# A change to a kernel

A Trainium2 kernel in raw Bass. Each change is traced through the code before it is run; then its result is given, and at the end why.

## The inputs

The reference program's inputs, by name, type and shape:

~~~text
L0_attn_x: float32 [1, 2048, 128]
L0_attn_w_qkv: float32 [128, 384]
L0_attn_w_o: float32 [128, 128]
L0_attn_log_scale: float32 [16]
L0_ffn_w1: float32 [512, 128]
L0_ffn_b1: float32 [512]
L0_ffn_w2: float32 [128, 512]
L0_ffn_b2: float32 [128]
L1_attn_W_q: float32 [128, 128]
L1_attn_W_k: float32 [128, 128]
L1_attn_W_v: float32 [128, 128]
L1_attn_W_o: float32 [128, 128]
L1_ffn_w_gate: int32 [384, 128]
L1_ffn_w_up: int32 [384, 128]
L1_ffn_w_down: int32 [128, 384]
~~~

## The kernel

This version passes the check below. Parts that the changes do not touch are left out, as marked.

~~~python
from contextlib import ExitStack
import numpy as np
import concourse.bass as bass
from concourse import mybir
FP32, BF16, I32 = mybir.dt.float32, mybir.dt.bfloat16, mybir.dt.int32
ALU = mybir.AluOpType
ACT = mybir.ActivationFunctionType
AX = mybir.AxisListType
P = 128
T, D = 2048, 128
H, DH = 16, 8
NT = T // P
BLK = 512
TPB = BLK // P
NB = T // BLK
TPU = 2
NU = NT // TPU
HG = 4
NG = H // HG
ROWS = 64
MROW = 48
VW = 32
HID0, HID1 = 512, 384
C0, C1 = HID0 // P, HID1 // P
EPS = 1e-5
SCALE = float(DH) ** -0.5
NEG = -1e30
FIRST = [sum(TPB * (q + 1) for q in range(b)) for b in range(NB + 1)]
STEPS = FIRST[NB]
LEAD = 20
HEAD = STEPS - LEAD
LAG = 2
NSLOT = 16
S_BANKS, E_BANKS, O_BANK, X_BANK = 0, 4, 6, 7
AT_BANKS, WO_BANKS = (0, 1, 2, 4), (3, 3, 3, 5)
TURNING = (4, 5, 7)
def block_of(step):
    return max(b for b in range(NB) if FIRST[b] <= step)
def rope_frequencies():
    gamma = np.asarray((14.134725142, 21.022039639, 25.01085758, 30.424876126), np.float32)
    inv0 = np.float32(1.0) / (gamma / gamma[0])
    inv1 = np.float32(10000.0) ** (np.float32(-2.0) * np.arange(DH // 2, dtype=np.float32) / np.float32(DH))
    return [float(v) for v in inv0], [float(v) for v in inv1.astype(np.float32)]
def wait(eng, sem, value):
    eng.wait_ge(sem, value)
    eng.sem_inc(wait.passed, 1)
class Chain:
    def __init__(self, eng, sem):
        self.eng, self.sem, self.n = eng, sem, 0
    def __call__(self, ins):
        self.n += 1
        ins.then_inc(self.sem, 1)
        self.eng.wait_ge(self.sem, self.n)
    def mark(self, ins):
        self.n += 1
        ins.then_inc(self.sem, 1)
        return self.n
def build(nc, x_in, w_qkv, w_o0, log_scale, w1, b1, w2, b2, w_q, w_k, w_v, w_o1, w_gate, w_up, w_down, out):
    ctx = ExitStack()
    with ctx:
        def sb(name, shape, dt):
            return ctx.enter_context(nc.sbuf_tensor(name, shape, dt))
        def sem(name):
            return ctx.enter_context(nc.semaphore(name))
        X = sb("x_res", [P, NT, D], FP32)
        XN = sb("x_norm", [P, NT, D], FP32)
        ATT = XN
        VX = sb("v_all", [P, NT, H, DH + 1], FP32)
        QKA = sb("q_and_k_all", [P, 2, H // 2, T], BF16)
        QA, KA = QKA[:, 0], QKA[:, 1]
# ... lines 71 to 73 left out
        VG = sb("v_group", [P, NT, HG, VW], FP32)
        WORK = sb("work", [P, 11264], FP32)
        SIN = sb("sin", [P, 2, NT, H * DH // 2], FP32)
        COS = sb("cos", [P, 2, NT, H * DH // 2], FP32)
        WQKV = sb("w_qkv_sb", [P, 2, 3 * D], FP32)
        WO = sb("w_o_sb", [P, 2, D], FP32)
        W1T = sb("w1_t", [P, HID0], FP32)
        W2T = sb("w2_t", [P, C0, D], FP32)
        WGT = sb("w_gate_t", [P, HID1], FP32)
        WUT = sb("w_up_t", [P, HID1], FP32)
        WDT = sb("w_down_t", [P, C1, D], FP32)
        B1 = sb("b1_sb", [P, C0], FP32)
        B2 = sb("b2_sb", [P, D], FP32)
        IDF = sb("ident_f", [P, P], FP32)
        IDB = sb("ident_b", [P, P], BF16)
        CM = sb("causal_b", [P, P], BF16)
        STAT = sb("ln_stat", [P, NT, 6], FP32)
        MV = sb("ln_mv", [P, NT, 2], FP32)
        VAR = sb("ln_var", [P, NT], FP32)
        ROOT = sb("ln_root", [P, NT], FP32)
        RSTD = sb("ln_rstd", [P, NT], FP32)
        MX = sb("max_parts", [P, NB, TPB, HG], FP32)
        NM = sb("neg_max", [P, TPB * HG], FP32)
        NR = sb("neg_max_rest", [P, 2, TPB * HG], FP32)
        MP = sb("neg_max_bf", [P, TPB, HG, 3], BF16)
        MT = sb("neg_max_rows", [HG * 3, 2, BLK], BF16)
        RD = sb("o_recip", [P, TPB, HG], FP32)
        PS = ctx.enter_context(nc.psum_tensor("ps", [P, 8, 512], FP32))
        def bank(n):
            return PS[:, n, :]
        def bank_bf(n):
            return PS[:, n, :].bitcast(BF16)
        def work(at, n):
            return WORK[:, at:at + n]
        PR = WORK[:, 0:NSLOT * BLK].rearrange("p (s n) -> p s n", s=NSLOT)
        OT = work(NSLOT * BLK, BLK)
# ... lines 110 to 113 left out
        wait.passed = sem("waits_passed")
# ... lines 115 to 122 left out
        POSI = sb("positions_i", [P, NT], I32)
        POSF = sb("positions_f", [P, NT], FP32)
        TH0 = sb("angles_unscaled", [P, NT, DH // 2], FP32)
        ESC = sb("exp_log_scale", [P, H], FP32)
        AL = sb("mean_abs", [P, 2, C0], FP32)
        SG1, SG2 = SIN[:, 1].rearrange("p i m -> p (i m)")[:, 0:512], COS[:, 1].rearrange("p i m -> p (i m)")[:, 0:512]
        WI = [w.rearrange("p (c n) -> p c n", c=C1) for w in (WGT[:, :], WUT[:, :])] + [WDT[:, :, :]]
        TURNED = [[WQKV[:, 1, n * P:(n + 1) * P] for n in range(3)] + [WO[:, 1, :]],
# ... lines 131 to 147 left out
        def load_biases(act):
            act.dma_start(ESC[:, :], log_scale.rearrange("(a n) -> a n", a=1).broadcast_to([P, H])).then_inc(ld_b, 16)
            act.wait_ge(ld_b, 16)
            act.activation(ESC[:, :], ESC[:, :], ACT.Exp).then_inc(scale_ready, 1)
            act.dma_start(B1[:, :], b1.rearrange("(c p) -> p c", p=P), allow_slow_non_contiguous=True).then_inc(ld_b, 16)
            act.dma_start(B2[:, :], b2.rearrange("(a n) -> a n", a=1).broadcast_to([P, D])).then_inc(ld_b, 16)
        def constants(pool):
            pool.iota(POSI[:, :], pattern=[[P, NT]], base=0, channel_multiplier=1).then_inc(pool_chain, 1)
            for m in (IDF, IDB, CM):
                pool.memset(m[:, :], 0.0).then_inc(pool_chain, 1)
            pool.wait_ge(pool_chain, 4)
            for m in (IDF, IDB):
                pool.affine_select(out=m[:, :], in_=m[:, :], compare_op=ALU.not_equal, fill=1.0,
                                   base=0, pattern=[[-1, P]], channel_multiplier=1).then_inc(ident_ready, 1)
            pool.affine_select(out=CM[:, :], in_=CM[:, :], compare_op=ALU.is_ge, fill=NEG,
                               base=0, pattern=[[-1, P]], channel_multiplier=1).then_inc(ident_ready, 1)
        def angles(eng, link, layer):
# ... lines 165 to 173 left out
            if layer == 0:
                eng.wait_ge(scale_ready, 1)
                e = ESC[:, :].unsqueeze(1).unsqueeze(3).broadcast_to([P, NT, H, DH // 2])
                link(eng.tensor_tensor(th4, t0, e, ALU.mult))
            else:
                link(eng.tensor_copy(th4, t0))
            magic = 1.5 * 2.0 ** 23
            link(eng.tensor_scalar(k, th, float(1 / (2 * np.pi)), magic, ALU.mult, ALU.add))
            eng.tensor_scalar(k, k, magic, None, ALU.subtract).then_inc(turns_ready, 1)
        def reduce_angles(dve, link, layer):
            th, k = (v[:, layer].rearrange("p i m -> p (i m)") for v in (SIN, COS))
            dve.wait_ge(turns_ready, layer + 1)
            c1 = 6.28125
            c2 = float(np.float32(np.round((2 * np.pi - c1) * 2 ** 21) / 2 ** 21))
            c3 = float(np.float32(2 * np.pi - c1 - c2))
            for c in (c1, c2, c3):
                link(dve.scalar_tensor_tensor(out=th, in0=k, scalar=-c, in1=th, op0=ALU.mult, op1=ALU.add))
            dve.tensor_scalar(th, th, 3.1415925, -3.1415925, ALU.min, ALU.max).then_inc(theta_ready, 1)
        def sines(act, layer):
            th, k = (v[:, layer].rearrange("p i m -> p (i m)") for v in (SIN, COS))
            act.wait_ge(theta_ready, layer + 1)
            act.activation(k, th, ACT.Sin, scale=0.5).then_inc(sin_ready, 1)
            act.activation(th, th, ACT.Sin).then_inc(sin_ready, 1)
        def cosines(eng, link, layer):
            k = COS[:, layer].rearrange("p i m -> p (i m)")
            eng.wait_ge(sin_ready, 2 * layer + 2)
            link(eng.tensor_tensor(k, k, k, ALU.mult))
            eng.tensor_scalar(k, k, -2.0, 1.0, ALU.mult, ALU.add).then_inc(tables, 1)
        def prepare_weights(dve, link):
# ... lines 203 to 205 left out
            for n, (s, red) in enumerate(((W1T[:, :].rearrange("p (c n) -> p c n", c=C0), P),
# ... lines 207 to 210 left out
                g2 = SG2.rearrange("p (c n) -> p c n", c=c)
                link(dve.tensor_reduce(al, s, AX.X, ALU.add, apply_absolute_value=True))
                link(dve.tensor_scalar(al, al, 1.0 / red, None, ALU.mult))
                link(dve.tensor_scalar(g1, s, 0.0, None, ALU.is_gt))
# ... lines 215 to 220 left out
        def turn_weights(pe, n):
            pe.wait_ge(ld_w, 16 * 10)
            if n >= 1:
                pe.wait_ge(raw_ready, 1)
            if n >= 4:
                pe.wait_ge(w_kept, n - 3)
            for c, src in enumerate(TURNED[n]):
                last = pe.transpose(PS[:, n % 4, c * P:(c + 1) * P], src, IDF[:, :])
            last.then_inc(w_turned, 1)
        def keep_weights(dve, n):
            dve.wait_ge(w_turned, n + 1)
            if n == 0:
                dve.tensor_copy(WQKV[:, 1, :], PS[:, 0, 0:3 * D])
                dve.tensor_copy(WO[:, 1, :], PS[:, 0, 3 * D:4 * D]).then_inc(w_kept, 1)
            else:
                dst = (W1T[:, :], W2T[:, :, :].rearrange("p c n -> p (c n)"), WGT[:, :], WUT[:, :],
                       WDT[:, :, :].rearrange("p c n -> p (c n)"))[n - 1]
                dve.tensor_copy(dst, PS[:, n % 4, 0:dst.shape[1]]).then_inc(w_kept, 1)
        def row_statistics(dve, link, blocks, var_ready, loaded=None):
            ts = slice(TPB * blocks[0], TPB * (blocks[-1] + 1))
            for b in blocks:
                if loaded:
                    dve.wait_ge(loaded[b], 16)
                for i in range(TPB * b, TPB * (b + 1)):
                    n = link.mark(dve.bn_stats(STAT[:, i, :], X[:, i, :]))
            dve.wait_ge(link.sem, n)
            for i in range(ts.start, ts.stop):
                m = link.mark(dve.bn_aggr(MV[:, i, :], STAT[:, i, :]))
            dve.wait_ge(link.sem, m)
            dve.tensor_scalar(VAR[:, ts], MV[:, ts, 1], EPS, None, ALU.add).then_inc(var_ready, 1)
        def root(act, n, blocks, var_ready, root_ready):
            ts = slice(TPB * blocks[0], TPB * (blocks[-1] + 1))
            act.wait_ge(var_ready, n)
            act.activation(ROOT[:, ts], VAR[:, ts], ACT.Sqrt).then_inc(root_ready, 1)
        def invert_roots(dve, link, n, blocks, root_ready):
            ts = slice(TPB * blocks[0], TPB * (blocks[-1] + 1))
            dve.wait_ge(root_ready, n)
            link(dve.reciprocal(RSTD[:, ts], ROOT[:, ts]))
            link(dve.tensor_tensor(ROOT[:, ts], RSTD[:, ts], RSTD[:, ts], ALU.mult))
            link(dve.tensor_tensor(ROOT[:, ts], ROOT[:, ts], VAR[:, ts], ALU.mult))
            link(dve.tensor_scalar(ROOT[:, ts], ROOT[:, ts], -0.5, 1.5, ALU.mult, ALU.add))
            link(dve.tensor_tensor(RSTD[:, ts], RSTD[:, ts], ROOT[:, ts], ALU.mult))
        def normalise_rows(dve, b):
            for i in range(TPB * b, TPB * (b + 1)):
                last = dve.tensor_scalar(XN[:, i, :], X[:, i, :], MV[:, i, 0:1], RSTD[:, i:i + 1],
                                         ALU.subtract, ALU.mult)
            return last
        def attention(layer):
            L = f"l{layer}_"
            p1_loaded = [sem(f"{L}max_operands{b}") for b in range(NB)]
            p2_loaded = [sem(f"{L}operands{b}") for b in range(NB)]
            m_written = [sem(f"{L}max_rows{b}") for b in range(NB)]
            v_loaded = sem(L + "v_group")
            s_full, s_read = sem(L + "scores_full"), sem(L + "scores_read")
            nm_ready, nm_chain, mp_ready = sem(L + "neg_max"), sem(L + "split_chain"), sem(L + "max_split")
            m_turned, m_kept = sem(L + "max_turned"), sem(L + "max_kept")
            e_full, e_done, masked = sem(L + "exp_in"), sem(L + "exp_done"), sem(L + "masked")
            pv_done, o_kept, o_turned = sem(L + "pv_done"), sem(L + "o_kept"), sem(L + "o_turned")
            recip, o_ready, normed = sem(L + "recip"), normalised[layer], att_normed[layer]
            turned, kept = sem(L + "xn_turned"), sem(L + "xn_kept")
            qkv_ready, qk_kept, v_kept = sem(L + "qkv_ready"), sem(L + "qk_kept"), sem(L + "v_kept")
            chain, rotated, rest1, rest2 = sem(L + "op_chain"), sem(L + "rotated"), sem(L + "rest1"), sem(L + "rest2")
            high, mid, low, doubled = sem(L + "high"), sem(L + "mid"), sem(L + "low"), sem(L + "doubled")
            edge, stacked, stored = sem(L + "edge"), sem(L + "stacked"), sem(L + "stacks_stored")
            QK = work(0, NU * 512).rearrange("p (u t a n) -> p u t a n", u=NU, t=TPU, a=2)
            ROT = [work(4096 + 512 * n, 512) for n in range(2)]
            tmp = [work(5120 + 256 * n, 256).rearrange("p (a t m) -> p t a m", t=TPU, a=2) for n in range(4)]
            R1, R2 = work(6144, 512), work(6656, 512)
            ASM = [work(7168 + 2048 * n, 2048).bitcast(BF16).rearrange("p (a t h c) -> p a t h c", t=TPU, a=2, h=H)
                   for n in range(2)]
            XNV = VG[:, :, :, :].rearrange("p i j c -> p (i j c)")
            def rows_of(v):
                return v.rearrange("p (r d) -> p r d", d=DH)
            def asm_rows(u, n):
                return ASM[u % 2].rearrange("p a t h c -> p (a t h) c")[:, :, DH * n:DH * (n + 1)]
            def part(u, a, n):
                return ASM[u % 2][:, a].rearrange("p t h c -> p (t h) c")[:, :, DH * n:DH * (n + 1)]
            def words(u, a):
                return ASM[u % 2][:, a].rearrange("p t h c -> p (t h) c").bitcast(I32)\
                    .rearrange("p r (n w) -> p r n w", w=DH // 2)
            BESIDE = {2: range(0, 1), 3: range(1, 3), 4: range(3, 4), 5: range(4, 6), 6: range(6, 8), 7: range(8, 12)}
            BEHIND = range(12, LEAD)
            M_END = {FIRST[b + 1] - 1: b for b in range(NB)}
            PREPARE = 22
            TURN_WEIGHTS = {23: (0,), 28: (1, 2, 3), 29: (4, 5)}
            TURN_ATT, PROJECT_ATT = {31: 0, 33: 1, 35: 2}, {32: 0, 34: 1, 36: 2}
            M_TURN, O_TURN, O_KEEP = 2, 4, 2
            def max_step(t):
                b = block_of(t)
                c, q = divmod(t - FIRST[b], TPB)
                return b, c, q, (BLK if c < b else P * (q + 1))
            def exp_step(s):
                b = block_of(s)
                kt = s - FIRST[b]
                return b, kt, P * max(0, kt - TPB * b)
            def beside(g, s, nxt):
                return (g, s + LEAD) if s < HEAD else (nxt, s - HEAD) if nxt is not None else None
            def maxima_ended(g, s, nxt, ago):
                t = s + LEAD - ago
                who, t = (g, t) if t < STEPS else (nxt, t - STEPS)
                return (who, M_END[t]) if t in M_END and who is not None else None
            def block_ended(g, s, prev, ago):
                t = s - ago
                who, t = (g, t) if t >= 0 else (prev, t + STEPS)
                return (who, M_END[t]) if t in M_END and who is not None else None
            def drive(eng, step):
                for s in range(HEAD):
                    step(0, s, None, None)
                with eng.Fori(0, NG - 1) as g:
                    for s in range(HEAD, STEPS):
                        step(g, s, None, g + 1)
                    for s in range(HEAD):
                        step(g + 1, s, g, None)
                for s in range(HEAD, STEPS):
                    step(NG - 1, s, None, None)
            def wait_for(eng, sem, value):
                if not (isinstance(value, int) and value <= 0):
                    if eng.engine in (mybir.EngineType.Pool, mybir.EngineType.SP):
                        wait(eng, sem, value)
                    else:
                        eng.wait_ge(sem, value)
            USES = []
            for s in range(STEPS):
                USES += [(s, "exp", j) for j in range(HG)]
                USES += [(s, "max", M_END[e]) for e in M_END if (e - LEAD + M_TURN - s) % STEPS == 0]
                USES += [(s, "out", M_END[e]) for e in M_END if (e + O_TURN - s) % STEPS == 0]
            assert len(USES) % len(TURNING) == 0
            def turning_bank(s, kind, n):
                return TURNING[USES.index((s % STEPS, kind, n)) % len(TURNING)]
            def max_bank(g, b):
                at = FIRST[b + 1] - 1 - LEAD + M_TURN
                return X_BANK if isinstance(g, int) and g == 0 and at < 0 else turning_bank(at, "max", b)
            def out_bank(b):
                return turning_bank(FIRST[b + 1] - 1 + O_TURN, "out", b)
            def bank_free(g, s, kind, n, prev):
                at = USES.index((s, kind, n)) - len(TURNING)
                while True:
                    if at < 0 and prev is None:
                        return e_done, 0
                    s, kind, n = USES[at % len(USES)]
                    before = 0 if at >= 0 else -1
                    if kind == "exp":
                        return e_done, g * (4 * STEPS) + (before * 4 * STEPS + 4 * s + n + 1)
                    if kind == "max":
                        ahead = 1 if s >= HEAD + M_TURN else 0
                        if not (isinstance(g, int) and g + before + ahead == NG):
                            return m_kept, g * NB + ((before + ahead) * NB + n + 1)
                    if kind == "out":
                        behind = 1 if s < O_TURN else 0
                        if not (isinstance(g, int) and g + before - behind < 0):
                            return o_ready, g * NB + ((before - behind) * NB + n + 1)
                    at -= len(TURNING)
            def sync(sp):
                if layer == 0:
                    load_inputs(sp)
                def load_max(g, b):
                    cols = slice(BLK * b, BLK * (b + 1))
                    for j in range(HG):
                        rows = slice(ROWS * (j % 2), ROWS * (j % 2) + 32)
                        sp.dma_start(QK1[32 * j:32 * j + 32, :, cols],
                                     QKA[rows, :, bass.ds(g * 2 + j // 2, 1), cols].squeeze(2)).then_inc(p1_loaded[b], 16)
                def load_exp(g, b):
                    cols = slice(BLK * b, BLK * (b + 1))
                    for j in range(2):
                        rows = slice(ROWS * j, ROWS * (j + 1))
                        sp.dma_start(K2[rows, j:HG:2, cols], KA[rows, bass.ds(g * 2, 2), cols]).then_inc(p2_loaded[b], 16)
                    sp.dma_start(Q2[:, :, cols], QA[:, bass.ds(g * 2, 2), cols]).then_inc(p2_loaded[b], 16)
                def write_max(g, b):
                    wait_for(sp, m_kept, g * NB + (b + 1))
                    wait_for(sp, p2_loaded[b], g * 48 + 48)
                    for j in range(HG):
                        at = ROWS * (j % 2) + MROW
                        sp.dma_start(Q2[at:at + 3, j // 2, BLK * b:BLK * (b + 1)], MT[3 * j:3 * j + 3, b % 2, :])\
                          .then_inc(m_written[b], 16)
                for b in range(NB):
                    sp.wait_ge(stored, 8 * (b + 1))
                    load_max(0, b)
                    if b == NB - 1:
                        write_max(0, 0)
                    sp.wait_ge(zeroed, 1)
                    load_exp(0, b)
                write_max(0, 1)
                with sp.Fori(0, NG - 1) as g:
                    write_max(g, 2)
                    for b in range(NB):
                        wait_for(sp, s_full, g * (2 * STEPS) + 2 * (FIRST[NB - 1] + TPB * (b + 1)))
                        load_max(g + 1, b)
                    write_max(g, 3)
                    for b in range(NB):
                        wait_for(sp, e_full, g * (4 * STEPS) + 4 * (FIRST[NB - 1] + TPB * (b + 1)))
                        load_exp(g + 1, b)
                        if b < 2:
                            write_max(g + 1, b)
                write_max(NG - 1, 2)
                write_max(NG - 1, 3)
                for b in range(NB):
                    sp.wait_ge(p1_loaded[b], 64 * NG)
                    sp.wait_ge(p2_loaded[b], 48 * NG)
                    sp.wait_ge(m_written[b], 64 * NG)
            def tensor(pe):
                def maxima(g, t, pairs=(0, 1)):
                    b, c, q, w = max_step(t)
                    if t == FIRST[b] and 0 in pairs:
                        wait_for(pe, p1_loaded[b], g * 64 + 64)
                    at = P * (TPB * b + q)
                    for pair in pairs:
                        wait_for(pe, s_read, g * (2 * STEPS) + (2 * t + pair - 1))
                        for j in (2 * pair, 2 * pair + 1):
                            rows = slice(32 * j, 32 * j + 32)
                            last = pe.matmul(PS[:, S_BANKS + j, 0:w], QK1[rows, 0, at:at + P],
                                             QK1[rows, 1, BLK * c:BLK * c + w], start=True, stop=(c < b))
                        if c == b:
                            for j in (2 * pair, 2 * pair + 1):
                                last = pe.matmul(PS[:, S_BANKS + j, w - P:w], IDB[:, :], CM[:, :],
                                                 start=False, stop=True)
                        last.then_inc(s_full, 1)
                def turn_max(g, b, at=None):
                    wait_for(pe, mp_ready, g * NB + (b + 1))
                    if at is None:
                        wait_for(pe, m_kept, b)
                    else:
                        wait_for(pe, *bank_free(*at))
                    for q in range(TPB):
                        last = pe.transpose(bank_bf(max_bank(g, b))[0:3 * HG, q * P:(q + 1) * P],
                                            MP[:, q, :, :].rearrange("p j n -> p (j n)"), IDB[:, :])
                    last.then_inc(m_turned, 1)
                def scores(g, s, j, prev):
                    b, kt, q0 = exp_step(s)
                    if kt == 0 and j == 0:
                        wait_for(pe, p2_loaded[b], g * 48 + 48)
                        wait_for(pe, m_written[b], g * 64 + 64)
                    wait_for(pe, *bank_free(g, s, "exp", j, prev))
                    pe.matmul(PS[:, turning_bank(s, "exp", j), 0:BLK - q0], K2[:, j, kt * P:(kt + 1) * P],
                              Q2[:, j // 2, BLK * b + q0:BLK * (b + 1)], start=True, stop=True).then_inc(e_full, 1)
                def product(g, s):
                    b, kt, q0 = exp_step(s)
                    if kt == 0:
                        wait_for(pe, o_kept, g * NB + b)
                        wait_for(pe, v_loaded, g * NB + (b + 1))
                    wait_for(pe, e_done, g * (4 * STEPS) + 4 * (s + 1))
                    if kt >= TPB * b:
                        wait_for(pe, masked, g * NT + (kt + 1))
                    for j in range(HG):
                        last = pe.matmul(PS[VW * j:VW * (j + 1), O_BANK, q0:BLK], VG[:, kt, j, :],
                                         PR[:, (4 * s + j) % NSLOT, 0:BLK - q0],
                                         start=(kt == 0), stop=(kt == TPB * (b + 1) - 1))
                    last.then_inc(pv_done, 1)
                def turn_output(g, b, at=None):
                    wait_for(pe, o_kept, g * NB + (b + 1))
                    if at is not None:
                        wait_for(pe, *bank_free(*at))
                    for q in range(TPB):
                        last = pe.transpose(PS[:, out_bank(b), q * P:(q + 1) * P], OT[:, q * P:(q + 1) * P], IDF[:, :])
                    last.then_inc(o_turned, 1)
                def lead(g, t):
                    maxima(g, t)
                    if t - M_TURN in M_END:
                        turn_max(g, M_END[t - M_TURN])
                def step(g, s, prev, nxt):
                    at = beside(g, s, nxt)
                    scores(g, s, 0, prev)
                    if at:
                        maxima(*at, (0,))
                    scores(g, s, 1, prev)
                    if s >= LAG:
                        product(g, s - LAG)
                    elif prev is not None:
                        product(prev, STEPS + s - LAG)
                    scores(g, s, 2, prev)
                    if at:
                        maxima(*at, (1,))
                    scores(g, s, 3, prev)
                    if who := maxima_ended(g, s, nxt, M_TURN):
                        turn_max(*who, (g, s, "max", who[1], prev))
                    if who := block_ended(g, s, prev, O_TURN):
                        turn_output(*who, (g, s, "out", who[1], prev))
                    if isinstance(g, int) and g == NG - 1 and s >= HEAD:
                        if s == PREPARE:
                            pe.wait_ge(s_read, NG * 2 * STEPS)
                        if layer == 0:
                            for n in TURN_WEIGHTS.get(s, ()):
                                turn_weights(pe, n)
                        if s in TURN_ATT:
                            pe.wait_ge(w_kept, len(TURNED))
                            turn_attention(pe, layer, TURN_ATT[s])
                        if s in PROJECT_ATT:
                            project_attention(pe, layer, PROJECT_ATT[s])
                def turn(b):
                    pe.wait_ge(normed, b + 1)
                    if b >= 2:
                        pe.wait_ge(kept, b - 1)
                    for t in range(TPB):
                        last = pe.transpose(PS[:, O_BANK + b % 2, t * P:(t + 1) * P], XN[:, TPB * b + t, :], IDF[:, :])
                    last.then_inc(turned, 1)
                def project(u):
                    pe.wait_ge(kept, u // 2 + 1)
                    if u >= 2:
                        pe.wait_ge(v_kept, u - 1)
                    for t in range(TPU):
                        at = P * (TPU * u + t)
                        last = pe.matmul(PS[:, TPU * (u % 2) + t, 0:3 * D], XNV[:, at:at + P], WQKV[:, layer, :],
                                         start=True, stop=True)
                    last.then_inc(qkv_ready, 1)
                def stack(u):
                    pe.wait_ge(low, u + 1)
                    pe.wait_ge(doubled, u + 1)
                    pe.wait_ge(edge, min(4, 3 + u))
                    for f in range(4):
                        n = 4 * u + f
                        if n >= 3:
                            pe.wait_ge(stored, n - 2)
                        for k in range(4):
                            for t in range(TPU):
                                h = 8 * (f % 2) + 2 * k
                                last = pe.transpose(
                                    bank_bf(E_BANKS + n % 3)[:, (TPU * k + t) * P:(TPU * k + t + 1) * P],
                                    ASM[u % 2][:, f // 2, t, h:h + 2, :].rearrange("p h c -> p (h c)"), IDB[:, :])
                        last.then_inc(stacked, 1)
                pe.wait_ge(ident_ready, 3)
                turn(0)
                turn(1)
                pe.wait_ge(ld_qkv, 16)
                project(0)
                project(1)
                turn(2)
                project(2)
                project(3)
                turn(3)
                for u in range(NU):
                    if u == 0:
                        for n in range(4, NU):
                            project(n)
                    stack(u)
                    for t in BESIDE.get(u, ()):
                        lead(0, t)
                for t in BEHIND:
                    lead(0, t)
                pe.wait_ge(stored, 4 * NU)
                pe.wait_ge(m_kept, 2)
                drive(pe, step)
                for s in range(STEPS - LAG, STEPS):
                    product(NG - 1, s)
                pe.wait_ge(o_ready, NG * NB - 1)
                pe.wait_ge(m_kept, NG * NB)
                turn_output(NG - 1, NB - 1)
            def vector(dve):
                def reduce(g, t):
                    b, c, q, w = max_step(t)
                    if t == FIRST[b]:
                        wait_for(dve, nm_ready, g * NB + b)
                    for pair in range(2):
                        wait_for(dve, s_full, g * (2 * STEPS) + (2 * t + pair + 1))
                        dve.tensor_reduce(MX[:, c, q, 2 * pair:2 * pair + 2],
                                          PS[:, S_BANKS + 2 * pair:S_BANKS + 2 * pair + 2, 0:w], AX.X, ALU.max)\
                           .then_inc(s_read, 1)
                    if t in M_END:
                        wait_for(dve, s_read, g * (2 * STEPS) + 2 * (t + 1))
                        wait_for(dve, mp_ready, g * NB + b)
                        dve.tensor_reduce(NM[:, :], MX[:, 0:b + 1, :, :].rearrange("p c q j -> p (q j) c"),
                                          AX.X, ALU.max, negate=True).then_inc(nm_ready, 1)
                def keep_max(g, b):
                    wait_for(dve, m_turned, g * NB + (b + 1))
                    before = g * 64 + (64 if b >= 2 else 0)
                    wait_for(dve, m_written[(b - 2) % NB], before)
                    dve.tensor_copy(MT[:, b % 2, :], bank_bf(max_bank(g, b))[0:3 * HG, 0:BLK]).then_inc(m_kept, 1)
                def normalise(g, b):
                    wait_for(dve, o_turned, g * NB + (b + 1))
                    o = bank(out_bank(b)).rearrange("p (q j c) -> p q j c", q=TPB, j=HG)
                    dve.reciprocal(RD[:, :, :], o[:, :, :, DH]).then_inc(recip, 1)
                    wait_for(dve, recip, g * NB + (b + 1))
                    dst = ATT[:, TPB * b:TPB * (b + 1), bass.ds(g * (HG * DH), HG * DH)]
                    dve.tensor_tensor(dst.rearrange("p q (j d) -> p q j d", d=DH), o[:, :, :, 0:DH],
                                      RD[:, :, :].unsqueeze(3).broadcast_to([P, TPB, HG, DH]), ALU.mult)\
                       .then_inc(o_ready, 1)
                def lead(g, t):
                    reduce(g, t)
                    if t - M_TURN in M_END:
                        keep_max(g, M_END[t - M_TURN])
                def step(g, s, prev, nxt):
                    if at := beside(g, s, nxt):
                        reduce(*at)
                    if at := maxima_ended(g, s, nxt, M_TURN):
                        keep_max(*at)
                    if at := block_ended(g, s, prev, O_TURN):
                        normalise(*at)
                    if isinstance(g, int) and g == NG - 1 and s >= HEAD:
                        if layer == 0 and s == PREPARE:
                            prepare_weights(dve, Chain(dve, dve_chain))
                        if layer == 0 and s == max(TURN_WEIGHTS):
                            for n in range(len(TURNED)):
                                keep_weights(dve, n)
                        if s in PROJECT_ATT:
                            keep_attention(dve, layer, PROJECT_ATT[s])
                            add_attention(dve, link, layer, PROJECT_ATT[s])
                def rotate(u):
                    dve.wait_ge(qk_kept, u + 1)
                    x1, x2 = (QK[:, u].rearrange("p t a (m two) -> p t a m two", two=2)[:, :, :, :, n] for n in (0, 1))
                    y1, y2 = (ROT[u % 2].rearrange("p (a t m two) -> p t a m two", a=2, t=TPU, two=2)[:, :, :, :, n]
                              for n in (0, 1))
                    cos, sin = (v[:, layer, TPU * u:TPU * (u + 1), :].unsqueeze(2).broadcast_to([P, TPU, 2, D // 2])
                                for v in (COS, SIN))
                    if u >= 1:
                        dve.wait_ge(rotated, u)
                    dve.tensor_tensor(tmp[0], x1, cos, ALU.mult)
                    dve.tensor_tensor(tmp[1], x2, sin, ALU.mult)
                    dve.tensor_tensor(tmp[2], x1, sin, ALU.mult)
                    link(dve.tensor_tensor(tmp[3], x2, cos, ALU.mult))
                    dve.tensor_tensor(y1, tmp[0], tmp[1], ALU.subtract)
                    dve.tensor_tensor(y2, tmp[2], tmp[3], ALU.add).then_inc(rotated, 1)
                link = Chain(dve, chain)
                if layer == 0:
                    row_statistics(dve, link, range(NB), var_ready[0], ld_x)
                    invert_roots(dve, link, 1, range(NB), root_ready[0])
                    for b in range(NB):
                        normalise_rows(dve, b).then_inc(normed, 1)
                        if b == 0:
                            reduce_angles(dve, link, 0)
                else:
                    invert_roots(dve, link, 2, (NB - 1,), root_ready[2])
                    normalise_rows(dve, NB - 1).then_inc(normed, 1)
# ... lines 641 to 643 left out
                rotate(0)
                for u in range(NU):
                    dve.wait_ge(high, u + 1)
                    if u >= 1:
                        dve.wait_ge(rest2, u)
                    dve.tensor_tensor(rows_of(R1), rows_of(ROT[u % 2]), asm_rows(u, 0), ALU.subtract).then_inc(rest1, 1)
                    if u + 1 < NU:
                        rotate(u + 1)
                    dve.wait_ge(mid, u + 1)
# ... lines 653 to 655 left out
                    for t in BESIDE.get(u - 1, ()):
                        lead(0, t)
                for t in (*BESIDE[NU - 1], *BEHIND):
                    lead(0, t)
                drive(dve, step)
                normalise(NG - 1, NB - 1)
            def scalar(act):
                def keep_output(g, b):
                    wait_for(act, pv_done, g * STEPS + FIRST[b + 1])
                    wait_for(act, o_turned, g * NB + b)
                    act.activation(OT[:, :], bank(O_BANK), ACT.Copy).then_inc(o_kept, 1)
                def step(g, s, prev, nxt):
                    b, kt, q0 = exp_step(s)
                    wait_for(act, pv_done, g * STEPS + (s - NSLOT // HG + 1))
                    for j in range(HG):
                        e = 4 * s + j
                        wait_for(act, e_full, g * (4 * STEPS) + (e + 1))
                        act.activation(PR[:, e % NSLOT, 0:BLK - q0], PS[:, turning_bank(s, "exp", j), 0:BLK - q0],
                                       ACT.Exp, scale=SCALE).then_inc(e_done, 1)
                        if j == 1 and (at := block_ended(g, s, prev, O_KEEP)):
                            keep_output(*at)
                def keep_turned(b):
                    act.wait_ge(turned, b + 1)
                    act.activation(XNV[:, BLK * b:BLK * (b + 1)], bank(O_BANK + b % 2), ACT.Copy).then_inc(kept, 1)
                def keep_qkv(u):
                    act.wait_ge(qkv_ready, u + 1)
                    banks = slice(TPU * (u % 2), TPU * (u % 2) + TPU)
                    act.activation(QK[:, u].rearrange("p t a n -> p t (a n)"), PS[:, banks, 0:2 * D], ACT.Copy)\
                       .then_inc(qk_kept, 1)
                    act.activation(VX[:, TPU * u:TPU * (u + 1), :, 0:DH],
                                   PS[:, banks, 2 * D:3 * D].rearrange("p t (h d) -> p t h d", d=DH), ACT.Copy)\
                       .then_inc(v_kept, 1)
                def store(n):
                    u, f = divmod(n, 4)
                    act.wait_ge(stacked, n + 1)
                    dst = (QA, KA)[f // 2][:, 4 * (f % 2):4 * (f % 2) + 4, TPU * P * u:TPU * P * (u + 1)].bitcast(I32)
                    act.copy(dst, PS[:, E_BANKS + n % 3, :].bitcast(I32).rearrange("p (s n) -> p s n", s=4))\
                       .then_inc(stored, 1)
                def write_high(u):
                    act.wait_ge(rotated, u + 1)
                    if u >= 2:
                        act.wait_ge(stacked, 4 * (u - 1))
                    act.activation(asm_rows(u, 0), rows_of(ROT[u % 2]), ACT.Copy).then_inc(high, 1)
# ... lines 699 to 713 left out
                keep_turned(3)
                for u in range(NU):
                    if u >= 1:
                        store(4 * (u - 1))
                        store(4 * (u - 1) + 1)
                    if 2 * u + 5 < NU:
                        keep_qkv(2 * u + 4)
                    act.wait_ge(rest1, u + 1)
                    act.activation(asm_rows(u, 3), rows_of(R1), ACT.Copy).then_inc(mid, 1)
                    if u >= 1:
                        store(4 * (u - 1) + 2)
                        store(4 * (u - 1) + 3)
                    if 2 * u + 5 < NU:
                        keep_qkv(2 * u + 5)
                    if u + 1 < NU:
                        write_high(u + 1)
                    act.wait_ge(rest2, u + 1)
# ... lines 731 to 733 left out
                for f in range(4):
                    store(4 * (NU - 1) + f)
                drive(act, step)
                keep_output(NG - 1, NB - 1)
            def gpsimd(pool):
                def load_v(g, b):
                    tiles = slice(TPB * b, TPB * (b + 1))
                    pool.tensor_copy(VG[:, tiles, :, 0:DH + 1], VX[:, tiles, bass.ds(g * HG, HG), :]).then_inc(v_loaded, 1)
# ... lines 742 to 754 left out
                def lead(g, t):
                    if t in M_END:
                        split_max(g, M_END[t])
                def step(g, s, prev, nxt):
                    b, kt, q0 = exp_step(s)
                    n = s - LAG - 1 - FIRST[NB - 1]
                    if n > 0 and n % TPB == 0 and nxt is not None:
                        wait_for(pool, pv_done, g * STEPS + (s - LAG - 1))
                        load_v(nxt, n // TPB - 1)
                    if s == LAG and prev is not None:
                        wait_for(pool, pv_done, g * STEPS)
                        load_v(g, NB - 1)
                    if kt >= TPB * b:
                        wait_for(pool, e_done, g * (4 * STEPS) + 4 * (s + 1))
                        v = PR[:, 4 * s % NSLOT:4 * s % NSLOT + HG, 0:P]
                        pool.affine_select(out=v, in_=v, compare_op=ALU.is_ge, fill=0.0, base=0,
                                           pattern=[[0, HG], [1, P]], channel_multiplier=-1).then_inc(masked, 1)
                    if at := maxima_ended(g, s, nxt, 0):
                        split_max(*at)
# ... lines 774 to 789 left out
                if layer == 0:
                    pool.memset(K2[:, :, :].bitcast(I32), 0).then_inc(zeroed, 1)
                    pool.memset(VX[:, :, :, DH:DH + 1], 1.0).then_inc(zeroed, 1)
                for u in range(NU):
                    pool.wait_ge(high, u + 1)
                    for a, to in ((0, slice(1, 5, 3)), (1, slice(2, 6, 3))):
# ... lines 796 to 802 left out
                    for t in BESIDE.get(u - 1, ()):
                        lead(0, t)
                pool.wait_ge(v_kept, NU)
                pool.wait_ge(qkv_ready, NU)
                pool.memset(VG[:, :, :, :], 0.0).then_inc(zeroed, 1)
                pool.wait_ge(zeroed, 3 + layer)
                for b in range(NB):
                    load_v(0, b)
                for t in (*BESIDE[NU - 1], *BEHIND):
                    lead(0, t)
                drive(pool, step)
            return sync, tensor, vector, scalar, gpsimd
        AT = work(8704, T)
        def turn_attention(pe, layer, b):
            pe.wait_ge(normalised[layer], (NG - 1) * NB + b + 1)
            for t in range(TPB):
                last = pe.transpose(PS[:, AT_BANKS[b], t * P:(t + 1) * P], ATT[:, TPB * b + t, :], IDF[:, :])
            last.then_inc(a_turned[layer], 1)
        def keep_attention(dve, layer, b):
            dve.wait_ge(a_turned[layer], b + 1)
            dve.tensor_copy(AT[:, BLK * b:BLK * (b + 1)], bank(AT_BANKS[b])).then_inc(a_kept[layer], 1)
        def project_attention(pe, layer, b):
            pe.wait_ge(a_kept[layer], b + 1)
            if 1 <= b < NB - 1:
                pe.wait_ge(added[layer], b)
            for t in range(TPB):
                at = P * (TPB * b + t)
                last = pe.matmul(PS[:, WO_BANKS[b], t * P:(t + 1) * P], AT[:, at:at + P], WO[:, layer, :],
                                 start=True, stop=True)
            last.then_inc(projected[layer], 1)
        def add_attention(dve, link, layer, b):
            dve.wait_ge(projected[layer], b + 1)
            x = X[:, TPB * b:TPB * (b + 1), :].rearrange("p t d -> p (t d)")
            dve.tensor_tensor(x, x, bank(WO_BANKS[b]), ALU.add).then_inc(added[layer], 1)
            dve.wait_ge(added[layer], b + 1)
            row_statistics(dve, link, (b,), var_ready[2 * layer + 1])
        def feed_forward(layer):
            L = f"l{layer}_"
            normed, turned, kept = sem(L + "ff_normed"), sem(L + "ff_turned"), sem(L + "ff_kept")
            hid_full, hid_done, gate_done = sem(L + "hid_full"), sem(L + "hid_done"), sem(L + "gate_done")
            down, chain, stored = sem(L + "down"), sem(L + "ff_chain"), sem(L + "stored")
            x_done = sem(L + "x_done")
            ln = 2 * layer + 1
            nh = (C0, C1)[layer]
            XNT = VG[:, :, :, :].rearrange("p i j c -> p (i j c)")
            HT = [work(2048 + 512 * n, 512) for n in range(2 * nh)]
            GT = [work(6144 + 512 * n, 512) for n in range(2)]
            def tensor(pe):
                def turn(b):
                    pe.wait_ge(normed, b + 1)
                    if b >= 2:
                        pe.wait_ge(kept, b - 1)
                    for t in range(TPB):
                        last = pe.transpose(PS[:, O_BANK + b % 2, t * P:(t + 1) * P], XN[:, TPB * b + t, :], IDF[:, :])
                    last.then_inc(turned, 1)
                def up(b):
                    pe.wait_ge(kept, b + 1)
                    if b == 0:
                        pe.wait_ge(added[layer], NB - 1)
                    xs = XNT[:, BLK * b:BLK * (b + 1)]
                    for c in range(nh):
                        for k, w in enumerate((W1T,) if layer == 0 else (WGT, WUT)):
                            n = ((1, 2)[layer]) * (nh * b + c) + k
                            if n >= 4:
                                pe.wait_ge(hid_done if layer == 0 or k else gate_done,
                                           n - 3 if layer == 0 else (n - 4) // 2 + 1)
                            pe.matmul(bank(n % 4), w[:, c * P:(c + 1) * P], xs, start=True, stop=True).then_inc(hid_full, 1)
                def back(b):
                    pe.wait_ge(hid_done, nh * (b + 1))
                    pe.wait_ge(added[layer], NB)
                    if b >= 2:
                        pe.wait_ge(x_done, b - 1)
                    w = (W2T, WDT)[layer]
                    for t in range(TPB):
                        for c in range(nh):
                            last = pe.matmul(PS[:, E_BANKS + b % 2, t * P:(t + 1) * P],
                                             HT[nh * (b % 2) + c][:, t * P:(t + 1) * P], w[:, c, :],
                                             start=(c == 0), stop=(c == nh - 1))
                    last.then_inc(down, 1)
# ... lines 882 to 891 left out
            def scalar(act):
                root(act, NB - 1, range(NB - 1), var_ready[ln], root_ready[ln])
                for b in range(NB):
                    act.wait_ge(turned, b + 1)
                    act.activation(XNT[:, BLK * b:BLK * (b + 1)], bank(O_BANK + b % 2), ACT.Copy).then_inc(kept, 1)
                    if b == 0:
                        root(act, NB, (NB - 1,), var_ready[ln], root_ready[ln])
                        if layer == 0:
                            act.wait_ge(ld_b, 48)
                    for c in range(nh):
                        n = nh * b + c
                        if layer == 0:
# ... lines 904 to 906 left out
                            act.activation(HT[nh * (b % 2) + c], bank(n % 4), ACT.Gelu, bias=B1[:, c:c + 1])\
                               .then_inc(hid_done, 1)
                        else:
                            act.wait_ge(hid_full, 2 * n + 1)
                            if n >= 2:
# ... lines 912 to 916 left out
            def vector(dve):
                link = Chain(dve, chain)
                def add(b):
                    dve.wait_ge(down, b + 1)
                    x = X[:, TPB * b:TPB * (b + 1), :]
                    o = bank(E_BANKS + b % 2).rearrange("p (t d) -> p t d", t=TPB)
                    if layer == 0:
                        tmp = XN[:, TPB * b:TPB * (b + 1), :]
                        link(dve.tensor_tensor(tmp, o, B2[:, :].unsqueeze(1).broadcast_to([P, TPB, D]), ALU.add))
                        dve.tensor_tensor(x, x, tmp, ALU.add).then_inc(x_done, 1)
                        dve.wait_ge(x_done, b + 1)
                        row_statistics(dve, link, (b,), var_ready[2])
                    else:
                        dve.tensor_tensor(x, x, o, ALU.add).then_inc(x_done, 1)
                invert_roots(dve, link, 1, range(NB - 1), root_ready[ln])
# ... lines 932 to 941 left out
                for b in range(NB):
                    if layer == 1:
# ... lines 944 to 951 left out
                        if b >= 1:
                            add(b - 1)
                    else:
                        if b == NB - 1:
                            invert_roots(dve, link, 1, range(NB - 1), root_ready[2])
# ... lines 957 to 961 left out
            def sync(sp):
                if layer == 1:
                    for b in range(NB):
                        sp.wait_ge(x_done, b + 1)
                        sp.dma_start(out[0, BLK * b:BLK * (b + 1), :].rearrange("(i p) d -> p i d", p=P),
                                     X[:, TPB * b:TPB * (b + 1), :]).then_inc(stored, 16)
                    sp.wait_ge(stored, 16 * NB)
            return sync, tensor, vector, scalar
        att0, ff0, att1, ff1 = attention(0), feed_forward(0), attention(1), feed_forward(1)
        with nc.Block() as block:
            @block.sync
            def _(sp):
                att0[0](sp)
                att1[0](sp)
                ff1[0](sp)
            @block.tensor
            def _(pe):
                for part in (att0, ff0, att1, ff1):
                    part[1](pe)
            @block.vector
            def _(dve):
                for part in (att0, ff0, att1, ff1):
                    part[2](dve)
            @block.scalar
            def _(act):
                for part in (att0, ff0, att1, ff1):
                    part[3](act)
            @block.gpsimd
            def _(pool):
                att0[4](pool)
                att1[4](pool)
_INS = ['L0_attn_x', 'L0_attn_w_qkv', 'L0_attn_w_o', 'L0_attn_log_scale', 'L0_ffn_w1', 'L0_ffn_b1', 'L0_ffn_w2',
        'L0_ffn_b2', 'L1_attn_W_q', 'L1_attn_W_k', 'L1_attn_W_v', 'L1_attn_W_o', 'L1_ffn_w_gate', 'L1_ffn_w_up',
        'L1_ffn_w_down']
def kernel(**inputs):
# ... lines 997 to 1002 left out
    for name in _INS:
        a = _np.ascontiguousarray(inputs[name])
        arrays[f"in_{name}"] = a
        args.append(nc.dram_tensor(f"in_{name}", a.shape, _mybir.dt.from_np(a.dtype), kind="ExternalInput").ap())
    args.append(nc.dram_tensor("out_x", (1, T, D), _mybir.dt.float32, kind="ExternalOutput").ap())
# ... lines 1008 to 1011 left out
~~~

## The check

Each version is built for the chip and then run in the instruction-level simulator with its race detector on. The run must end, and the outputs must be finite and agree with the reference within bounds. A version can fail by a data race, a semaphore race, a deadlock, NaN or inf, wrong values, a read of memory that it has not written, or a refusal by the build. The simulator fills memory that was never written with NaN and refuses most reads of bytes that still belong to an earlier tile.

## Change 1, to the kernel above

~~~diff
--- before.py
+++ after.py
@@ -300,6 +300,7 @@
                     .rearrange("p r (n w) -> p r n w", w=DH // 2)
             BESIDE = {2: range(0, 1), 3: range(1, 3), 4: range(3, 4), 5: range(4, 6), 6: range(6, 8), 7: range(8, 12)}
             BEHIND = range(12, LEAD)
+            WARM, WARM0 = 3, 0
             M_END = {FIRST[b + 1] - 1: b for b in range(NB)}
             PREPARE = 22
             TURN_WEIGHTS = {23: (0,), 28: (1, 2, 3), 29: (4, 5)}
@@ -472,8 +473,14 @@
                     for q in range(TPB):
                         last = pe.transpose(PS[:, out_bank(b), q * P:(q + 1) * P], OT[:, q * P:(q + 1) * P], IDF[:, :])
                     last.then_inc(o_turned, 1)
+                def stay_warm(n):
+                    for _ in range(n):
+                        pe.matmul(PS[:, O_BANK, 0:P], IDB[:, :], CM[:, :], start=True, stop=True)
                 def lead(g, t):
-                    maxima(g, t)
+                    maxima(g, t, (0,))
+                    stay_warm(WARM if t >= 12 else WARM0)
+                    maxima(g, t, (1,))
+                    stay_warm(WARM if t >= 12 else WARM0)
                     if t - M_TURN in M_END:
                         turn_max(g, M_END[t - M_TURN])
                 def step(g, s, prev, nxt):
~~~

### Trace

1. Hunks in order.
 - Hunk 1 adds the constants `WARM, WARM0 = 3, 0`.
 - Hunk 2 adds `stay_warm(n)`: n matmuls of `IDB` by `CM` into `PS[:, O_BANK, 0:P]` (bank 6, 512 bytes per partition), with no wait and no increment. `lead` now calls `maxima` once per pair, with `stay_warm` after each: 3 matmuls when t >= 12, otherwise 0.

2. Does splitting `maxima` alter its waits? The `p1_loaded` wait is guarded by `0 in pairs`, so it stays on the first call. Each pair still waits `s_read` at `2 * t + pair - 1` and increments `s_full` once. For t=12 those are 23 and 24; for t=19, 37 and 38. The order of increments is the old one, pair 0 then pair 1.

3. Are the new operands legal and written? `IDB` and `CM` are bf16 [128,128] in SBUF, and the output is fp32, 128 columns inside one bank. `pe.wait_ge(ident_ready, 3)` precedes everything in this part. The values are 0 or about -1e30, finite, and nothing intends to read them. Closed.

4. When do warm matmuls run? `BESIDE[7]` is t=8..11, all with `WARM0` = 0. `BEHIND` is t=12..19: 8 trips of 6 matmuls, 48 per layer. They follow `stack(7)` in the TensorE stream and precede `pe.wait_ge(stored, 4 * NU)`.

5. Who else uses bank 6 then? `stack` writes `bank_bf(E_BANKS + n % 3)`, so banks 4, 5 and 6. For u=7: n=28 takes bank 5, n=29 bank 6, n=30 bank 4, n=31 bank 5. ScalarE's `store(29)` reads `PS[:, E_BANKS + n % 3, :]`, all of bank 6, and then increments `stored` to 30. The first warm matmul overwrites words 0..127 of that bank.

6. Does `stack` itself wait for that read? Its line is `pe.wait_ge(stored, n - 2)`. The last, n=31, waits for 29, which covers stores 0..28. `store(29)` is the next one and is not covered. An earlier bank 6 user, n=26, is closed by n=29's wait for 27.

7. Could a wait between n=31 and the first warm matmul imply `stored >= 30`?
 - `p1_loaded[2] >= 64` at t=12: SP issues `load_max(0, 2)` after `stored >= 24`. Only b=3 waits for 32, and t=12 belongs to b=2.
 - `s_read >= 23`: VectorE reaches t=11 after its u=7 trip. That trip feeds `rest2`, hence `low` = 8, which `stack(7)` needs before n=28. Its left-out lines therefore cannot wait for store 29 without a cycle in the passing code. The printed waits in its leads are `nm_ready`, `s_full`, `s_read`, `mp_ready` >= 1, and `m_turned`/`m_written` in `keep_max`.
 - `mp_ready` >= 1 comes from GpSimd's split of block 0, led at t=3 in its u=5 trip. That is before `stack(7)` too, since trip 7 must still supply `doubled` = 8.
 - ScalarE after `store(31)` enters `drive`, where its first Exp needs `e_full`, raised by TensorE after the leads.
 None carries store 29.

8. Does a later warm matmul gain an order? At t=13 `turn_max(0, 1)` waits `mp_ready` >= 2 and `m_kept` >= 1; it comes after that trip's warm calls, and the body of `split_max` is left out. The 6 matmuls of t=12 are unordered whatever it holds.

9. Is program order or elapsed time enough? The two accesses are on TensorE and ScalarE, which are unsynchronised instruction streams. The Trainium skill's PSUM page says that a TensorE write and a ScalarE read in one bank and quadrant at the same time raise `PSUM_COLLISION`, and it asks for a semaphore guard by bank. Store 29 usually ends during leads 8..11, but no semaphore says so. If late, it would copy overwritten words into `KA` (f=1 of u=7 selects `QA`), so correcting this: f // 2 is 0 for f=1, and the damage would be in `QA`.

10. Remaining bank 6 users. `turn(0)` and `turn(2)` were evacuated under `kept`, waited for by `project`. `product` begins block 0 with `start=True` at q0=0 over columns 0..511 and all four quadrants, clearing the written bits and replacing the junk. `keep_output` waits for `pv_done`. `turn_max` in the leads uses bank 7 (11-20+2 = -7). These are ordered.

11. Weighing. Values would probably come out right on the usual timing, and no hang is added. The unordered pair, `store(29)` reading bank 6 against the warm matmuls of t=12, exists on every schedule, in both layers. The covering wait, `stored` >= 32, stands after the leads. The forecast is a data race reported in layer 0.

Verdict before the run: it fails with a data race (chance of passing: 7 in 100).

### Result

The version failed with a data race.

~~~text
PsumBankConflict: PSUM bank conflict (core 0): PE WRITE(ps) and the earlier Activation READ(ps) both use PSUM bank 6, partitions 0-31, and nothing orders them: the earlier instruction is Activation instruction #89 and engine PE is only synchronized with Activation instructions through #88.
Prior Instruction I-8889 : ACT TensorCopy wait:S[l0_stacked]>=30 out=[dt.int32@q_and_k_all_set+4992:[[16384, 128], [1024, 4], [1, 128]]] in=[dt.int32@ps_set+3072:[[4096, 128], [1, 512]]]  update:S[l0_stacks_stored]++1
Current Instruction I-1260 :  PE Matmult out=[dt.float32@ps_set+3072:[[4096, 128], [1, 128]]] in=[dt.bfloat16@causal_b_set:[[128, 128], [1, 128]], dt.bfloat16@ident_b_set:[[128, 128], [1, 128]]] start_tensor_calc=True stop_tensor_calc=True tile_size=(128, 128) tile_position=(0, 0) 
~~~

## Trying a fix

Steps 5 to 8 found this fault. The prior `S[l0_stacked]>=30` read, `stored`'s increment 30, is `store(29)` on bank 6; the current PE Matmult of `ident_b` and `causal_b` is the first warm one at t=12. PE must wait for `stored` >= 30 before `BEHIND`.

~~~diff
--- before.py
+++ after.py
@@ -561,4 +561,5 @@
                     for t in BESIDE.get(u, ()):
                         lead(0, t)
+                pe.wait_ge(stored, 4 * NU - 2)
                 for t in BEHIND:
                     lead(0, t)
~~~

4 * NU - 2 is 30, so `store(29)`, the last reader of bank 6, is complete before any warm matmul, in both layers. Stores 30 and 31 use banks 4 and 5, and their increments follow the 30 counted ones on ScalarE. Stores 28 and 29 need `stacked`, already issued by `stack(7)`, and nothing from t >= 12, so no cycle appears. The remaining risk is a second conflict on bank 6 that the first hid; `product` follows in TensorE order with `start=True`. Chance of passing: 94 in 100.

The patched version passed the check.

The pass confirms that `stored` >= 30 closes the conflict, and no second fault appeared behind it in either layer; the patched version was not run on a chip. The patch cures the fault. It gives up an overlap: the t=12 scores, on banks 0 to 3, now wait for store 29 too. Inside `lead`, before the first `stay_warm` at t=12, the wait would leave pair 0 free; that placement was not run.

## Why change 1 failed

The Trainium skill's PSUM page decides the case: two engines on one bank and quadrant need an order by semaphore between them, whether or not they touch the same bytes. Here they do: a warm matmul overwrites words 0 to 127 of the bank that `store(29)` reads. Before the change the leads wrote only banks 0 to 3 and 7, so the wait for `stored` after them was early enough for `drive`. By that page, an overlap on a chip raises `PSUM_COLLISION` and can give the reader wrong data.

The trace in hindsight. Steps 5 and 6 decided it, and they hold. Step 9 corrects its own slip on the destination: f=1 gives f // 2 = 0, so it is `QA`, and the message's output offset 4992 = 4 × 1024 + 896 agrees. Step 7 rested partly on left-out lines for the path through `rest2`, `low` and `doubled`; the message settles that doubt, because nothing carried TensorE past Activation instruction #88. Step 8 left `split_max` open without depending on it. Step 11's claim for layer 1 follows from the shared code, but the failing run named only layer 0.

To carry over. When matmuls are added that write a PSUM bank, list every user of that bank before them, the rotating ones included. Check that some wait ahead of the first new write covers the last access by another engine. The waits already there may not: the rotation of three banks here waits only for the store three back.
